# A change to a kernel

A Trainium2 kernel in Tile for eight cores. Each change is traced through the code before it is run; then its result is given, and at the end why.

## The inputs

From the reference program:

~~~python
kernel_name = 'mk_adaln_d1_jaxref_r4_e2a5cf'
~~~

The reference program's inputs, by name, type and shape, before any split over the cores:

~~~text
L0_attn_hidden_states: bfloat16 [4, 1024, 256]
L0_attn_Wq: bfloat16 [1024, 256]
L0_attn_Wk: bfloat16 [1024, 256]
L0_attn_Wv: bfloat16 [1024, 256]
L0_attn_Wa: bfloat16 [16, 256]
L0_attn_ba: bfloat16 [16]
L0_attn_Wb: bfloat16 [16, 256]
L0_attn_bb: bfloat16 [16]
L0_attn_conv_q_w: bfloat16 [1024, 1, 4]
L0_attn_conv_q_b: bfloat16 [1024]
L0_attn_conv_k_w: bfloat16 [1024, 1, 4]
L0_attn_conv_k_b: bfloat16 [1024]
L0_attn_conv_v_w: bfloat16 [1024, 1, 4]
L0_attn_conv_v_b: bfloat16 [1024]
L0_attn_Wg: bfloat16 [1024, 256]
L0_attn_bg: bfloat16 [1024]
L0_attn_Wo: bfloat16 [256, 1024]
L0_ffn_router_w: bfloat16 [8, 256]
L0_ffn_w1: bfloat16 [8, 512, 256]
L0_ffn_b1: bfloat16 [8, 512]
L0_ffn_w2: bfloat16 [8, 256, 512]
L0_ffn_b2: bfloat16 [8, 256]
L0_c: bfloat16 [4, 256]
L0_wmod: bfloat16 [256, 1536]
~~~

## The kernel

This version passes the check below.

~~~python
from concourse import mybir
import concourse.bass as bass
from concourse.replica_groups import get_hbm_peer
BF = mybir.dt.bfloat16
F32 = mybir.dt.float32
I32 = mybir.dt.int32
U16 = mybir.dt.uint16
ACT = mybir.ActivationFunctionType
ALU = mybir.AluOpType
AX = mybir.AxisListType
def input_shard_spec():
    ab = ("core_a", "core_b")
    return {
        "L0_attn_hidden_states": (ab, None, None),
        "L0_attn_Wq": ("hbm", None),
        "L0_attn_Wk": ("hbm", None),
        "L0_attn_Wv": ("hbm", None),
        "L0_attn_Wg": ("hbm", None),
        "L0_attn_Wa": ("hbm", None),
        "L0_attn_Wb": ("hbm", None),
        "L0_attn_ba": ("hbm",),
        "L0_attn_bb": ("hbm",),
        "L0_attn_conv_q_w": ("hbm", None, None),
        "L0_attn_conv_k_w": ("hbm", None, None),
        "L0_attn_conv_v_w": ("hbm", None, None),
        "L0_attn_conv_q_b": ("hbm",),
        "L0_attn_conv_k_b": ("hbm",),
        "L0_attn_conv_v_b": ("hbm",),
        "L0_attn_bg": ("hbm",),
        "L0_attn_Wo": (None, "hbm"),
        "L0_c": (ab, None),
    }
CLIP = 5.0
THR = 5.0
def kernel(tc, ins, outs):
    nc = tc.nc
    V, S, G, T = nc.vector, nc.scalar, nc.gpsimd, nc.tensor
    pid = nc.partition_id()
    x_in = ins["L0_attn_hidden_states"]
    NC_, NP, CH = 16, 4, 64
    U = NC_ * NP
    import contextlib
    es = contextlib.ExitStack()
    cst = es.enter_context(tc.sbuf_pool(name="cst", bufs=1))
    big = es.enter_context(tc.sbuf_pool(name="big", bufs=1))
    wk = es.enter_context(tc.sbuf_pool(name="wk", bufs=2))
    ps = es.enter_context(tc.psum_pool(name="ps", bufs=1))
    def psum(shape, dt=F32, tag="pt"):
        t = ps.tile([128, 512], F32, name=tag, tag=tag, bufs={"pt": 5, "pi": 3}[tag])
        n = 1
        for s in shape[1:]:
            n *= s
        v = t[:] if dt == F32 else t[:].bitcast(dt)
        v = v[:, 0:n]
        if len(shape) == 3:
            v = v.rearrange("p (a b) -> p a b", a=shape[1])
        elif len(shape) == 4:
            v = v.rearrange("p (a b c) -> p a b c", a=shape[1], b=shape[2])
        return v
    def q3(n):
        return ins[f"L0_attn_{n}"].rearrange("(a p) -> a p", p=128)
    crow = cst.tile([2, 128], BF, name="crow")
    nc.scalar.dma_start(out=crow[:], in_=ins["L0_c"][0].rearrange("(a p) -> a p", p=128))
    xt = big.tile([128, 8, 256], BF, name="xt", tag="xt")
    nc.sync.dma_start(out=xt[:, 0:4], in_=x_in[0, 0:512].rearrange("(a p) d -> p a d", p=128))
    wmod = big.tile([128, 2, 1536], BF, name="wmod", tag="sA")
    wmv = ins["L0_wmod"].rearrange("(a p) n -> p a n", p=128)
    nc.sync.dma_start(out=wmod[:, :, 0:512], in_=wmv[:, :, 0:512])
    WT_ = {}
    def load_w(n):
        WT_[n] = big.tile([128, 2, 512], BF, name=f"W{n}T", tag=f"W{n}T")
        nc.sync.dma_start_transpose(out=WT_[n][:], in_=ins[f"L0_attn_W{n}"][:, :])
    load_w("k")
    wab = cst.tile([16, 256], BF, name="wab")
    nc.scalar.dma_start(out=wab[0:8, :], in_=ins["L0_attn_Wa"][:, :])
    nc.scalar.dma_start(out=wab[8:16, :], in_=ins["L0_attn_Wb"][:, :])
    nc.sync.dma_start(out=xt[:, 4:8], in_=x_in[0, 512:1024].rearrange("(a p) d -> p a d", p=128))
    cw = {}
    for n in "kqv":
        cw[n] = cst.tile([128, 4, 4], BF, name=f"cw{n}")
    def load_cw(n):
        nc.sync.dma_start(out=cw[n][:], in_=ins[f"L0_attn_conv_{n}_w"].rearrange("(a p) o k -> p a (o k)", p=128))
    load_cw("k")
    brow = cst.tile([16, 128], BF, name="brow")
    for i, n in ((1, "conv_k_b"), (0, "conv_q_b"), (2, "conv_v_b"), (3, "bg")):
        nc.sync.dma_start(out=brow[4 * i:4 * i + 4, :], in_=q3(n))
    abb = cst.tile([1, 16], BF, name="abb")
    nc.sync.dma_start(out=abb[:, 0:8], in_=ins["L0_attn_ba"].rearrange("(o a) -> o a", o=1))
    nc.sync.dma_start(out=abb[:, 8:16], in_=ins["L0_attn_bb"].rearrange("(o a) -> o a", o=1))
    load_w("q")
    load_cw("q")
    load_w("v")
    load_cw("v")
    nc.sync.dma_start(out=wmod[:, :, 512:1536], in_=wmv[:, :, 512:1536])
    load_w("g")
    rwn = cst.tile([8, 256], BF, name="rwn")
    nc.sync.dma_start(out=rwn[:], in_=ins["L0_ffn_router_w"][:, :])
    b1n = cst.tile([32, 128], BF, name="b1n")
    nc.sync.dma_start(out=b1n[:], in_=ins["L0_ffn_b1"].rearrange("e (a p) -> (e a) p", p=128))
    b2n = cst.tile([8, 256], BF, name="b2n")
    nc.sync.dma_start(out=b2n[:], in_=ins["L0_ffn_b2"][:, :])
    hfi = pid % 2
    xo = []
    for h in range(2):
        xo.append(big.tile([128, 2, 256], BF, name=f"xo{h}"))
        nc.sync.dma_start(out=xo[h][:], in_=x_in[0, bass.ds(hfi * 256 + h * 512, 256), :].rearrange("(a p) d -> p a d", p=128))
    WoT = big.tile([128, 4, 256], BF, name="WoT")
    nc.sync.dma_start_transpose(out=WoT[:], in_=ins["L0_attn_Wo"][:, :])
    w1T = big.tile([128, 8, 2, 512], BF, name="w1T")
    w2a = big.tile([128, 4, 4, 256], BF, name="w2a")
    for e in range(8):
        nc.sync.dma_start_transpose(out=w1T[:, e], in_=ins["L0_ffn_w1"][e])
        if e < 4:
            nc.sync.dma_start_transpose(out=w2a[:, e], in_=ins["L0_ffn_w2"][e])
    w2T = [w2a, None]
    ident = cst.tile([128, 128], BF, name="ident")
    V.memset(ident[:], 0.0)
    G.affine_select(out=ident[:], in_=ident[:], compare_op=ALU.not_equal, fill=1.0, base=0,
                    pattern=[[-1, 128]], channel_multiplier=1)
    identf = cst.tile([128, 128], F32, name="identf")
    V.tensor_copy(identf[:], ident[:])
    id2 = cst.tile([128, 64], BF, name="id2")
    V.tensor_tensor(id2[:], ident[:, 0:64], ident[:, 64:128], op=ALU.add)
    ones = cst.tile([128, 64], BF, name="ones")
    V.memset(ones[:], 1.0)
    zer = cst.tile([128, 64], F32, name="zer")
    V.memset(zer[:], 0.0)
    epsc = cst.tile([128, 1], F32, name="epsc")
    V.memset(epsc[:], 1e-5)
    stmp = cst.tile([128, 32], BF, name="stmp")
    G.memset(stmp[:], 1.0)
    G.affine_select(out=stmp[:], in_=stmp[:], compare_op=ALU.is_ge, fill=0.0, base=0,
                    pattern=[[-4, 32]], channel_multiplier=1)
    G.affine_select(out=stmp[:], in_=stmp[:], compare_op=ALU.is_ge, fill=0.0, base=3,
                    pattern=[[4, 32]], channel_multiplier=-1)
    selc = cst.tile([128, 16], BF, name="selc")
    G.tensor_tensor(selc[:], stmp[:, 0:16], stmp[:, 16:32], op=ALU.add)
    dm = cst.tile([128, 4], F32, name="dm")
    V.tensor_reduce(dm[:], identf[:].rearrange("p (k a) -> p a k", a=4), axis=AX.X, op=ALU.add)
    e63 = cst.tile([128, 2, 64], F32, name="e63")
    V.tensor_copy(e63[:, 0], identf[:, 63:64].to_broadcast([128, 64]))
    V.tensor_copy(e63[:, 1], identf[:, 127:128].to_broadcast([128, 64]))
    def transp(dst, src, rows, cols):
        p = psum([128, rows], BF)
        T.transpose(p[0:cols, 0:rows], src, ident[0:rows, 0:rows])
        V.tensor_copy(dst, p[0:cols, 0:rows])
    cT = cst.tile([128, 2], BF, name="cT")
    csil = cst.tile([2, 128], BF, name="csil")
    S.activation(csil[:], crow[:], ACT.Silu)
    p = psum([128, 2], BF)
    T.transpose(p[:, 0:2], csil[:], ident[0:2, 0:2])
    S.copy(cT[:], p[:, 0:2])
    modc = cst.tile([128, 8], F32, name="modc")
    def mod_cols(i0, whichs):
        mp = psum([128, 4])
        for w_i, which in enumerate(whichs):
            for dt_ in range(2):
                col = which * 256 + dt_ * 128
                for kt in range(2):
                    T.matmul(mp[:, w_i * 2 + dt_:w_i * 2 + dt_ + 1], wmod[:, kt, col:col + 128], cT[:, kt:kt + 1],
                             start=(kt == 0), stop=(kt == 1))
        V.tensor_copy(modc[:, i0:i0 + 4], mp)
        V.tensor_scalar(modc[:, i0 + 2:i0 + 4], modc[:, i0 + 2:i0 + 4], 1.0, None, ALU.add)
    mod_cols(0, [0, 1])
    def layernorm_g(src, nt, dstT, off, sh_i, sc_i):
        mv = wk.tile([128, 8, 2], F32, name="mv")
        for t in range(nt):
            b6 = wk.tile([128, 6], F32, name="b6")
            V.bn_stats(b6[:], src[:, t])
            V.bn_aggr(mv[:, t], b6[:])
        rs = wk.tile([128, 8], F32, name="rs")
        S.activation(rs[:, 0:nt], mv[:, 0:nt, 1], ACT.Sqrt, bias=epsc[:])
        V.reciprocal(rs[:, 0:nt], rs[:, 0:nt])
        h0s = []
        for t in range(nt):
            h0 = wk.tile([128, 256], BF, name="h0", bufs=4)
            V.tensor_scalar(h0[:], src[:, t], mv[:, t, 0:1], rs[:, t:t + 1], ALU.subtract, ALU.mult)
            h0s.append(h0)
        yield
        for t in range(nt):
            h0 = h0s[t]
            p = psum([128, 2, 128], BF)
            for kt in range(2):
                T.transpose(p[:, kt], h0[:, kt * 128:(kt + 1) * 128], ident[:])
            for kt in range(2):
                dst = dstT[:, kt, off + t * 128:off + (t + 1) * 128]
                if kt == 0:
                    S.activation(dst, p[:, kt], ACT.Identity,
                                 bias=modc[:, sh_i + kt:sh_i + kt + 1], scale=modc[:, sc_i + kt:sc_i + kt + 1])
                else:
                    V.tensor_scalar(dst, p[:, kt], modc[:, sc_i + kt:sc_i + kt + 1], modc[:, sh_i + kt:sh_i + kt + 1],
                                    ALU.mult, ALU.add)
    def layernorm_T(*a):
        for _ in layernorm_g(*a):
            pass
    hT = big.tile([128, 2, 1024], BF, name="hT", tag="hT")
    layernorm_T(xt[:, 0:4], 4, hT, 0, 0, 2)
    bcol = cst.tile([128, 16], F32, name="bcol")
    transp(bcol[:], brow[:], 16, 128)
    wabT = cst.tile([128, 2, 2, 2, 4], BF, name="wabT")
    for kt in range(2):
        p = psum([128, 16], BF)
        T.transpose(p[:, 0:16], wab[:, kt * 128:(kt + 1) * 128], ident[0:16, 0:16])
        V.tensor_copy(wabT[:, kt].rearrange("p r a q -> p a q r"), p[:, 0:16].rearrange("p (a q r) -> p a q r", a=2, r=2))
    abbp = cst.tile([1, 2, 2, 4], BF, name="abbp")
    V.tensor_copy(abbp[:].rearrange("p r a q -> p a q r"), abb[:].rearrange("p (a q r) -> p a q r", a=2, r=2))
    KQ = [big.tile([128, 4, 2, 512], BF, name=f"KQ_{h}", tag=f"KQ{h}") for h in range(2)]
    vT = [big.tile([128, 4, 512], BF, name=f"vT_{h}", tag=f"vT{h}") for h in range(2)]
    gT = big.tile([128, 4, 1024], BF, name="gT")
    uT = {}
    for n, tg in (("k", "NG1"), ("q", "BP1"), ("v", "MQ1")):
        uT[n] = big.tile([128, 4, 1028], BF, name=f"u{n}", tag=tg)
        V.memset(uT[n][:, :, 0:3], 0.0)
    dst_of = {"k": lambda ct, hf: KQ[hf][:, ct, 0], "q": lambda ct, hf: KQ[hf][:, ct, 1], "v": lambda ct, hf: vT[hf][:, ct]}
    bi_of = {"q": 0, "k": 1, "v": 2}
    nev = [0]
    def proj_u(n, ct, hf):
        p = psum([128, 512])
        for kt in range(2):
            T.matmul(p, WT_[n][:, kt, ct * 128:(ct + 1) * 128], hT[:, kt, hf * 512:(hf + 1) * 512],
                     start=(kt == 0), stop=(kt == 1))
        d = uT[n][:, ct, 3 + hf * 512:3 + (hf + 1) * 512]
        if hf == 1 or (n == "k" and ct % 2 == 1):
            S.copy(d, p)
        else:
            V.tensor_copy(d, p)
    def make_dg(n):
        dgs = []
        dga = big.tile([128, 4, 4, 128], BF, name=f"dg{n}", tag={"k": "X", "v": "UW", "q": "Y"}[n])
        for ct in range(4):
            dg = dga[:, ct]
            G.tensor_tensor(dg, ident[:].unsqueeze(1).to_broadcast([128, 4, 128]),
                            cw[n][:, ct].unsqueeze(2).to_broadcast([128, 4, 128]), op=ALU.mult)
            dgs.append(dg)
        return dgs
    def conv(n, dgs, ct, hf):
        p = psum([128, 512])
        for j in range(4):
            T.matmul(p, dgs[ct][:, j], uT[n][:, ct, hf * 512 + j:hf * 512 + j + 512], start=(j == 0), stop=(j == 3))
        bi = bi_of[n]
        S.activation(dst_of[n](ct, hf), p, ACT.Silu, bias=bcol[:, bi * 4 + ct:bi * 4 + ct + 1])
    def project(n, hfs, dgs):
        tiles = [(ct, hf) for hf in hfs for ct in range(4)]
        proj_u(n, *tiles[0])
        for i in range(len(tiles)):
            if i + 1 < len(tiles):
                proj_u(n, *tiles[i + 1])
            conv(n, dgs, *tiles[i])
            yield
    def run(g, n=None):
        for i, _ in enumerate(g):
            if n is not None and i + 1 >= n:
                return
    def weave(main, fill, per):
        acc = 0.0
        for _ in main:
            acc += per
            while acc >= 1.0:
                acc -= 1.0
                next(fill, None)
    def chain(*gs):
        for g in gs:
            yield from g
    def project_g(hf):
        for ct in range(4):
            p = psum([128, 512])
            for kt in range(2):
                T.matmul(p, WT_["g"][:, kt, ct * 128:(ct + 1) * 128], hT[:, kt, hf * 512:(hf + 1) * 512],
                         start=(kt == 0), stop=(kt == 1))
            S.activation(gT[:, ct, hf * 512:(hf + 1) * 512], p, ACT.Silu, bias=bcol[:, 12 + ct:13 + ct])
            yield
    dgk = make_dg("k")
    run(project("k", [0], dgk))
    dgq = make_dg("q")
    pq0 = project("q", [0], dgq)
    run(pq0, 1)
    layernorm_T(xt[:, 4:8], 4, hT, 512, 0, 2)
    run(pq0, 1)
    zp = psum([128, 16, 8])
    for r in range(2):
        for c in range(16):
            for kt in range(2):
                T.matmul(zp[r * 64:(r + 1) * 64, c], hT[:, kt, c * 64:(c + 1) * 64], wabT[:, kt, r].rearrange("p a q -> p (a q)"),
                         start=(kt == 0), stop=(kt == 1))
    zb = psum([128, 8])
    for r in range(2):
        T.matmul(zb[r * 64:(r + 1) * 64], ones[0:1, 0:64], abbp[:, r].rearrange("p a q -> p (a q)"), start=True, stop=True)
    zbs = cst.tile([128, 8], F32, name="zbs")
    V.tensor_copy(zbs[:], zb)
    zs = cst.tile([128, 16, 8], F32, name="zs")
    V.tensor_tensor(zs[:], zp, zbs[:].unsqueeze(1).to_broadcast([128, 16, 8]), op=ALU.add)
    ab = cst.tile([128, 16, 2, 4], F32, name="ab")
    S.activation(ab[:], zs[:].rearrange("p c (a q) -> p c a q", a=2), ACT.Sigmoid)
    al2 = cst.tile([128, 2, 16, 4], F32, name="al2")
    aT = cst.tile([128, 2, 64], F32, name="aT")
    aH = cst.tile([128, 2, 64], BF, name="aH")
    Yx = cst.tile([128, 2, 4, 64], BF, name="Yx")
    GT = cst.tile([64, 2, 64], F32, name="GT")
    YG = cst.tile([64, 2, 4, 64], BF, name="YG")
    Gam = cst.tile([128, 64], F32, name="Gam")
    gamh = cst.tile([128, 64], BF, name="gamh")
    gcb = cst.tile([128, 64], F32, name="gcb")
    def alpha_chain():
        V.tensor_copy(al2[:], ab[:, :, 0].unsqueeze(1).to_broadcast([128, 2, 16, 4]))
        yield
        p = psum([128, 128])
        T.transpose(p, al2[:].rearrange("p a c q -> p (a c q)"), identf[:])
        V.tensor_copy(aT[:].rearrange("p a b -> p (a b)"), p)
        V.tensor_copy(aH[:], aT[:])
        V.tensor_tensor(aH[64:128], aT[64:128], aH[64:128], op=ALU.subtract)
        V.memset(aH[:, :, 0:1], 0.0)
        for r in range(2):
            V.tensor_tensor_scan(GT[:, r], aT[0:64, r], zer[0:64], 1.0, ALU.mult, ALU.add)
        yield
        p = psum([128, 64])
        T.transpose(p, GT[:].rearrange("p a b -> p (a b)"), identf[0:64, 0:64])
        V.tensor_copy(Gam[:], p)
        V.tensor_copy(gamh[:], Gam[:])
        yield
        p = psum([128, 64])
        T.matmul(p, e63[:].rearrange("p a b -> p (a b)"), Gam[:], start=True, stop=True)
        V.tensor_copy(gcb[:], p)
        for r in range(2):
            V.tensor_tensor(Yx[:, r], aH[:, r].unsqueeze(1).to_broadcast([128, 4, 64]),
                            dm[:].unsqueeze(2).to_broadcast([128, 4, 64]), op=ALU.mult)
            V.tensor_tensor(YG[:, r], GT[:, r].unsqueeze(1).to_broadcast([64, 4, 64]),
                            dm[0:64].unsqueeze(2).to_broadcast([64, 4, 64]), op=ALU.mult)
        yield
    nrm = cst.tile([128, 64], F32, name="nrm")
    rw = cst.tile([128, 64], F32, name="rw")
    def norms(h):
        n2 = psum([128, 64])
        for ct in range(4):
            ksq = wk.tile([128, 512], BF, name="ksq", tag="kr")
            kk = KQ[h][:, ct, 0]
            G.tensor_tensor(ksq[:], kk, kk, op=ALU.mult)
            for c in range(8):
                for r in range(2):
                    T.matmul(n2[r * 64:(r + 1) * 64, c * 4 + ct:c * 4 + ct + 1],
                             ksq[r * 64:(r + 1) * 64, c * 64:(c + 1) * 64], ones[r * 64:(r + 1) * 64, 0:1],
                             start=True, stop=True)
            yield
        us = slice(h * 32, (h + 1) * 32)
        S.activation(nrm[:, us], n2[:, 0:32], ACT.Sqrt)
        V.tensor_scalar(nrm[:, us], nrm[:, us], 1e-12, None, ALU.max)
        V.reciprocal(rw[:, us], nrm[:, us])
        V.scalar_tensor_tensor(rw[:, us], rw[:, us], -1.0, rw[:, us], ALU.mult, ALU.mult)
        V.tensor_scalar(nrm[:, us], nrm[:, us], -1.0, None, ALU.mult)
        rv = rw[:, us].rearrange("p (c q) -> p c q", q=4)
        V.tensor_tensor(rv, rv, ab[:, h * 8:(h + 1) * 8, 1], op=ALU.mult)
    zm = {}
    LV = [2, 4, 8, 16, 32]
    mtmp = cst.tile([128, 64], BF, name="mtmp")
    for m in LV:
        mtmp = wk.tile([128, 64], BF, name="mtmp")
        G.memset(mtmp[:], 1.0)
        nb = 64 // m
        v = mtmp[:].rearrange("p (b c) -> p b c", c=m)
        G.affine_select(out=v, in_=v, compare_op=ALU.is_ge, fill=0.0, base=-m,
                        pattern=[[-2 * m, nb], [0, m]], channel_multiplier=1)
        G.affine_select(out=v, in_=v, compare_op=ALU.is_ge, fill=0.0, base=2 * m - 1,
                        pattern=[[2 * m, nb], [0, m]], channel_multiplier=-1)
        z = cst.tile([128, 32], BF, name=f"zm{m}")
        G.tensor_tensor(z[:], mtmp[:, 0:32], mtmp[:, 32:64], op=ALU.add)
        zm[m] = z
    ym = cst.tile([128, 64], BF, name="ym")
    ymt = wk.tile([128, 2, 32, 2], BF, name="ymt")
    G.memset(ymt[:], 0.0)
    yv = ymt[:].rearrange("p a b e -> p (a b) e")
    G.affine_select(out=yv[:, :, 1], in_=yv[:, :, 1], compare_op=ALU.not_equal, fill=1.0, base=0,
                    pattern=[[-2, 64]], channel_multiplier=1)
    G.tensor_tensor(ym[:].rearrange("p (b e) -> p b e", e=2), ymt[:, 0], ymt[:, 1], op=ALU.add)
    BP, NG, MQ, Dh, AB = ([None, None] for _ in range(5))
    kap = cst.tile([128, 64], F32, name="kap")
    kqd = [nc.dram_tensor(f"kqd{h}", [128, 4, 2, 512], BF) for h in range(2)]
    def gram(h):
        BP[h] = big.tile([128, 32, 3, 64], BF, name=f"BP_{h}", tag=f"BP{h}")
        NG[h] = big.tile([128, 32, 2, 64], BF, name=f"NG_{h}", tag=f"NG{h}")
        MQ[h] = big.tile([128, 32, 2, 64], BF, name=f"MQ_{h}", tag=f"MQ{h}")
        Dh[h] = big.tile([128, 32, 64], BF, name=f"D_{h}", tag=("xt", "vT0")[h])
        AB[h] = big.tile([128, 32, 2, 64], BF, name=f"AB_{h}", tag=("AB0", "KQ0")[h])
        nc.sync.dma_start(out=kqd[h][:, :, :, :], in_=KQ[h][:])
        for cc in range(4):
            c2 = h * 4 + cc
            ul = slice(cc * 8, cc * 8 + 8)
            ug = slice(c2 * 8, c2 * 8 + 8)
            p = psum([128, 2, 256])
            pg = psum([128, 2, 256])
            for k in range(2):
                c = 2 * c2 + k
                for r in range(2):
                    T.matmul(p[r * 64:(r + 1) * 64, k], selc[:, c:c + 1].to_broadcast([128, 64]), Yx[:, r].rearrange("p a b -> p (a b)"),
                             start=True, stop=True)
                    T.matmul(pg[r * 64:(r + 1) * 64, k], selc[0:64, c:c + 1].to_broadcast([64, 64]), YG[:, r].rearrange("p a b -> p (a b)"),
                             start=True, stop=True)
            dw = wk.tile([128, 8, 64], BF, name="dw")
            G.tensor_tensor(dw[:], id2[:].unsqueeze(1).to_broadcast([128, 8, 64]),
                            rw[:, ug].unsqueeze(2).to_broadcast([128, 8, 64]), op=ALU.mult)
            G.tensor_tensor(MQ[h][:, ul, 1], id2[:].unsqueeze(1).to_broadcast([128, 8, 64]),
                            gcb[:, ug].unsqueeze(2).to_broadcast([128, 8, 64]), op=ALU.mult)
            D = Dh[h][:, ul]
            V.tensor_tensor_scan(D.rearrange("p a b -> p (a b)"), p.rearrange("p a b -> p (a b)"),
                                 dw[:].rearrange("p a b -> p (a b)"), 0.0, ALU.mult, ALU.add)
            for k in range(2):
                c = 2 * c2 + k
                cx = slice((cc * 2 + k) * 64, (cc * 2 + k + 1) * 64)
                g = psum([128, 4, 2, 64])
                for q in range(4):
                    for r in range(2):
                        R = slice(r * 64, (r + 1) * 64)
                        T.matmul(g[R, q], KQ[h][R, q, 0, cx], KQ[h][R, q, :, cx],
                                 start=True, stop=True)
                V.tensor_tensor(BP[h][:, cc * 8 + k * 4:cc * 8 + k * 4 + 4, 0:2], g,
                                D[:, k * 4:(k + 1) * 4].unsqueeze(2).to_broadcast([128, 4, 2, 64]), op=ALU.mult)
            for k in range(2):
                c = 2 * c2 + k
                V.tensor_tensor(MQ[h][:, cc * 8 + k * 4:cc * 8 + k * 4 + 4, 0], KQ[h][:, :, 1, (cc * 2 + k) * 64:(cc * 2 + k + 1) * 64],
                                pg[:, k].rearrange("p (q t) -> p q t", q=4), op=ALU.mult)
            pk = psum([128, 8, 64], BF)
            pv = psum([128, 8, 64], BF)
            for k in range(2):
                cx = slice((cc * 2 + k) * 64, (cc * 2 + k + 1) * 64)
                for q in range(4):
                    for r in range(2):
                        R = slice(r * 64, (r + 1) * 64)
                        T.transpose(pk[R, k * 4 + q], KQ[h][R, q, 0, cx], ident[R, R])
                        T.transpose(pv[R, k * 4 + q], vT[h][R, q, cx], ident[R, R])
            kr = wk.tile([128, 8, 64], BF, name="kr")
            S.copy(kr[:], pk)
            S.activation(AB[h][:, ul, 1], pk, ACT.Abs)
            V.tensor_reduce(kap[:, ug], AB[h][:, ul, 1], axis=AX.X, op=ALU.max)
            V.tensor_tensor(BP[h][:, ul, 2], pk, D[:, :, 63:64].to_broadcast([128, 8, 64]), op=ALU.mult)
            G.tensor_tensor(NG[h][:, ul, 1], kr[:], gamh[:, ug].unsqueeze(2).to_broadcast([128, 8, 64]), op=ALU.mult)
            V.tensor_tensor(NG[h][:, ul, 0], pv, nrm[:, ug].unsqueeze(2).to_broadcast([128, 8, 64]), op=ALU.mult)
            yield
    ZB = {}
    Ys_ = [None, None]
    def halves(t, hh, m):
        return t.rearrange("p u (b h c) -> p u b h c", h=2, c=m)[:, :, :, hh]
    def inverse(h):
        X = big.tile([128, 32, 64], BF, name="X", tag="X")
        Y = big.tile([128, 32, 64], BF, name="Y", tag="Y")
        for gi in range(4):
            us = slice(gi * 8, gi * 8 + 8)
            G.tensor_tensor(Y[:, us], BP[h][:, us, 0], ym[:].unsqueeze(1).to_broadcast([128, 8, 64]), op=ALU.mult)
            V.tensor_tensor(Y[:, us], Y[:, us], id2[:].unsqueeze(1).to_broadcast([128, 8, 64]), op=ALU.add)
        for gi in range(2):
            p = psum([128, 16, 64], BF, tag="pi")
            for u in range(16):
                for r in range(2):
                    R = slice(r * 64, (r + 1) * 64)
                    T.transpose(p[R, u], Y[R, gi * 16 + u], ident[R, R])
            S.copy(X[:, gi * 16:gi * 16 + 16], p)
        def zstep(m, gi):
            us = slice(gi * 16, (gi + 1) * 16)
            Xf = halves(X[:, us], 0, m)
            ZB[m, gi] = big.tile([128, 16, 64], BF, name="ZB", tag="ZB", bufs=4)
            G.tensor_copy(ZB[m, gi][:], id2[:].unsqueeze(1).to_broadcast([128, 16, 64]))
            z = psum([128, 16, 32], tag="pi")
            for u in range(16):
                for r in range(2):
                    R = slice(r * 64, (r + 1) * 64)
                    T.matmul(z[R, u].rearrange("p (b c) -> p b c", c=m), BP[h][R, gi * 16 + u, 0], Xf[R, u],
                             start=True, stop=True)
            Zf = halves(ZB[m, gi][:], 0, m)
            if m == 32:
                V.copy_predicated(Zf[:, :, 0], zm[m][:].bitcast(U16).unsqueeze(1).to_broadcast([128, 16, 32]), z)
            else:
                V.copy_predicated(Zf, zm[m][:].bitcast(U16).rearrange("p (b c) -> p b c", c=m).unsqueeze(1).to_broadcast([128, 16, 32 // m, m]),
                                  z.rearrange("p u (b c) -> p u b c", c=m))
        def upd(m, gi):
            us = slice(gi * 16, (gi + 1) * 16)
            Xf, Ys, Zf = halves(X[:, us], 0, m), halves(Y[:, us], 1, m), halves(ZB[m, gi][:], 0, m)
            px = None
            if m < 32:
                px = psum([128, 16, 32], tag="pi")
                pm = px.rearrange("p u (b c) -> p u b c", c=m)
                for u in range(16):
                    for r in range(2):
                        R = slice(r * 64, (r + 1) * 64)
                        T.matmul(pm[R, u], Y[R, gi * 16 + u], Zf[R, u], start=True, stop=True)
                S.copy(Xf, pm)
            py = psum([128, 16, 32], tag="pi")
            pm = py.rearrange("p u (b c) -> p u b c", c=m)
            for u in range(16):
                for r in range(2):
                    R = slice(r * 64, (r + 1) * 64)
                    T.matmul(pm[R, u], ZB[m, gi][R, u], Ys[R, u], start=True, stop=True)
            S.copy(Ys, pm)
        Ys_[h] = Y
        yield
        zstep(2, 0)
        yield
        for m in LV:
            zstep(m, 1)
            yield
            upd(m, 0)
            yield
            if m < 32:
                zstep(m * 2, 0)
                yield
            upd(m, 1)
            yield
    Sst_ = [None]
    yg = [None, None]
    UWs = [None, None]
    WTs = [None, None]
    def mats(h, Y):
        WTs[h] = big.tile([128, 32, 64], BF, name="WTt", tag=("hT", "X")[h])
        UW = big.tile([128, 32, 2, 64], BF, name="UW", tag="UW")
        UWs[h] = UW
        for gi in range(8):
            p = psum([128, 4, 2, 64])
            for u in range(4):
                for r in range(2):
                    R = slice(r * 64, (r + 1) * 64)
                    T.matmul(p[R, u], Y[R, gi * 4 + u], NG[h][R, gi * 4 + u], start=True, stop=True)
            S.copy(UW[:, gi * 4:gi * 4 + 4], p)
        for gi in range(8):
            p = psum([128, 4, 2, 64])
            for u in range(4):
                for r in range(2):
                    R = slice(r * 64, (r + 1) * 64)
                    T.matmul(p[R, u], UW[R, gi * 4 + u, 1], BP[h][R, gi * 4 + u, 1:3], start=True, stop=True)
            mq = MQ[h][:, gi * 4:gi * 4 + 4]
            V.tensor_tensor(mq, mq, p, op=ALU.add)
    def mats_b(h, Y):
        for gi in range(4):
            p = psum([128, 8, 64])
            for u in range(8):
                for r in range(2):
                    R = slice(r * 64, (r + 1) * 64)
                    T.matmul(p[R, u], NG[h][R, gi * 8 + u, 1], Y[R, gi * 8 + u], start=True, stop=True)
            S.copy(WTs[h][:, gi * 8:gi * 8 + 8], p)
    def scan(h):
        UW = UWs[h]
        Sst = Sst_[0]
        for cl in range(8):
            c = h * 8 + cl
            sp = psum([128, 4, 64])
            for q in range(4):
                for r in range(2):
                    R = slice(r * 64, (r + 1) * 64)
                    u = cl * 4 + q
                    T.matmul(sp[R, q], BP[h][R, u, 2], UW[R, u, 0], start=(q == 0), stop=False, skip_group_check=True)
            for q in range(4):
                for r in range(2):
                    R = slice(r * 64, (r + 1) * 64)
                    u = cl * 4 + q
                    T.matmul(sp[R, q], MQ[h][R, u, 1], Sst[R, c, q], start=False, stop=(q == 3), skip_group_check=True)
            S.copy(Sst[:, c + 1], sp)
            if cl % 2 == 0:
                op = psum([128, 4, 2, 64])
            for q in range(4):
                for r in range(2):
                    R = slice(r * 64, (r + 1) * 64)
                    u = cl * 4 + q
                    T.matmul(op[R, q, cl % 2], Sst[R, c, q], MQ[h][R, u, 0], start=True, stop=False, skip_group_check=True)
                    T.matmul(op[R, q, cl % 2], UW[R, u, 0], BP[h][R, u, 1], start=False, stop=True, skip_group_check=True)
            if cl % 2 == 1:
                ts = slice((c - 1) * 64, (c + 1) * 64)
                tl = slice((cl - 1) * 64, (cl + 1) * 64)
                V.tensor_tensor(yg[h][:, :, tl], op.rearrange("p q k t -> p q (k t)"), gT[:, :, ts], op=ALU.mult)
                bound_up(h, cl // 2)
                if cl > 1:
                    bound_main(h, cl // 2 - 1)
            yield
    onesf = cst.tile([128, 64], F32, name="onesf")
    V.memset(onesf[:], 1.0)
    flags = [None, None]
    bst = [None, None]
    def bound_up(h, cc):
        UW, Sst = UWs[h], Sst_[0]
        if cc == 0:
            bst[h] = (wk.tile([128, 32, 2], F32, name="rc", bufs=1), wk.tile([128, 32], F32, name="smx", bufs=1))
        ul = slice(cc * 8, cc * 8 + 8)
        up = psum([128, 8, 64])
        for r in range(2):
            R = slice(r * 64, (r + 1) * 64)
            T.matmul(up[R], ident[R, R], UW[R, ul, 0], start=True, stop=False, skip_group_check=True)
        for k in range(8):
            for r in range(2):
                R = slice(r * 64, (r + 1) * 64)
                T.matmul(up[R, k], WTs[h][R, cc * 8 + k], Sst[R, h * 8 + cc * 2 + k // 4, k % 4], start=False, stop=(k == 7),
                         skip_group_check=True)
        ua = wk.tile([128, 8, 64], BF, name="ua", tag="kr")
        S.activation(ua[:], up, ACT.Abs)
        mu = wk.tile([128, 8], F32, name="mu")
        V.tensor_reduce(mu[:], ua[:], axis=AX.X, op=ALU.max)
        G.tensor_tensor(AB[h][:, ul, 0], ua[:], kap[:, h * 32 + cc * 8:h * 32 + cc * 8 + 8].unsqueeze(2).to_broadcast([128, 8, 64]),
                        op=ALU.mult)
        G.tensor_tensor(AB[h][:, ul, 1], AB[h][:, ul, 1], mu[:].unsqueeze(2).to_broadcast([128, 8, 64]), op=ALU.mult)
        V.tensor_reduce(bst[h][1][:, ul], Sst[:, h * 8 + cc * 2:h * 8 + cc * 2 + 2].rearrange("p c q i -> p (c q) i"),
                        axis=AX.X, op=ALU.max, apply_absolute_value=True)
    def bound_main(h, cc):
        rc = bst[h][0]
        for j in range(2):
            pb = psum([128, 4, 2, 64])
            for k in range(4):
                u = cc * 8 + j * 4 + k
                for r in range(2):
                    R = slice(r * 64, (r + 1) * 64)
                    T.matmul(pb[R, k], Dh[h][R, u], AB[h][R, u], start=True, stop=True)
            V.tensor_reduce(rc[:, cc * 8 + j * 4:cc * 8 + j * 4 + 4], pb, axis=AX.X, op=ALU.min)
    def bound_end(h):
        us = slice(h * 32, h * 32 + 32)
        rc, sm = bst[h]
        p = psum([128, 128])
        T.transpose(p[0:32], sm[:], identf[:])
        s2 = wk.tile([32, 2], F32, name="s2", bufs=1)
        V.tensor_reduce(s2[:], p[0:32].rearrange("p (r j) -> p r j", r=2), axis=AX.X, op=ALU.max)
        p = psum([128, 32])
        for r in range(2):
            T.matmul(p[r * 64:(r + 1) * 64], s2[:, r:r + 1].to_broadcast([32, 64]), identf[0:32, 0:32], start=True, stop=True)
        tb = wk.tile([128, 32], F32, name="tb", bufs=1)
        V.tensor_tensor(tb[:], p, Gam[:, us], op=ALU.mult)
        V.tensor_tensor(sm[:], rc[:, :, 0], rc[:, :, 1], op=ALU.max)
        V.tensor_tensor(tb[:], tb[:], sm[:], op=ALU.subtract)
        V.tensor_scalar(tb[:], tb[:], THR, 0.5, ALU.is_le, ALU.is_lt)
        bad = wk.tile([128, 8], F32, name="bad", bufs=1)
        V.tensor_reduce(bad[:], tb[:].rearrange("p (c q) -> p c q", q=4), axis=AX.X, op=ALU.add)
        p = psum([128, 8])
        T.matmul(p[0:1], onesf[:, 0:1], bad[:], start=True, stop=True)
        fl = cst.tile([1, 9], F32, name=f"fl{h}")
        V.tensor_copy(fl[:, 0:8], p[0:1])
        V.tensor_reduce(fl[:, 8:9], p[0:1], axis=AX.X, op=ALU.add)
        fli = cst.tile([1, 1], I32, name=f"fli{h}")
        V.tensor_copy(fli[:], fl[:, 8:9])
        flags[h] = (fl, fli)
    def guard(h):
        fl, fli = flags[h]
        Sst = Sst_[0]
        fv = nc.values_load(fli[0:1, 0:1], min_val=0, max_val=65536, skip_runtime_bounds_check_because="a count")
        with tc.If(fv > 0):
            if h == 0:
                s4 = big.tile([128, 2, 2, 4, 64], F32, name="s4", tag="hT")
                sc = [s4[:, 0], s4[:, 1]] + [big.tile([128, 2, 4, 64], F32, name=f"sc{i}", tag=i)[:] for i in ("WqT", "WvT")]
            else:
                sc = [big.tile([128, 2, 4, 64], F32, name=f"sc{i}", tag="ZB", bufs=4)[:] for i in range(4)]
            pA = psum([128, 2, 4, 64])
            pB = psum([128, 4, 64])
            pu, pv = pA[:, 0], pA[:, 1]
            po = pB[:, :, 0]
            sd = big.tile([128, 2, 4, 64], F32, name="sd", tag="att")
            S32, K32 = sc[0][:, 0], sc[0][:, 1]
            Q32, Abc = sc[1][:, 0], sc[1][:, 1]
            Wk, m1 = sc[2][:, 0], sc[2][:, 1]
            z, zmx = sc[3][:, 0], sc[3][:, 1]
            yo, wv = sd[:, 0], sd[:, 1]
            kqt = big.tile([128, 12, 64], BF, name="kqc", tag="WgT")
            kqc = kqt[:, 0:8].rearrange("p (q k) t -> p q k t", k=2)
            dirty = cst.tile([128, 1], F32, name=f"dirty{h}")
            run = cst.tile([1, 1], F32, name=f"run{h}")
            runi = cst.tile([1, 1], I32, name=f"runi{h}")
            V.memset(dirty[:], 0.0)
            with tc.For_i(0, 8) as cl:
                c = cl + h * 8
                V.tensor_tensor(run[:], fl[:, bass.ds(cl, 1)], dirty[0:1], op=ALU.add)
                V.tensor_copy(runi[:], run[:])
                rv = nc.values_load(runi[0:1, 0:1], min_val=0, max_val=65536, skip_runtime_bounds_check_because="a count")
                with tc.If(rv > 0):
                    nc.sync.dma_start(out=kqt[:, 0:8], in_=kqd[h][:, :, :, bass.ds(cl * 64, 64)].rearrange("p q k t -> p (q k) t"))
                    V.tensor_copy(kqt[:, 8:12], NG[h][:, bass.ds(cl * 4, 4), 0])
                    V.tensor_copy(K32, kqc[:, :, 0])
                    V.tensor_copy(Q32, kqc[:, :, 1])
                    V.tensor_copy(S32.unsqueeze(1), Sst[:, bass.ds(c, 1)])
                    V.memset(zmx, 0.0)
                    for src, dst in ((ab[:, bass.ds(c, 1), 0], Abc), (rw[:, bass.ds(c * 4, 4)], Wk)):
                        ac = wv[:, 0, 0:4]
                        V.tensor_copy(ac if dst is Wk else ac.unsqueeze(1), src)
                        V.tensor_tensor(m1, id2[:].unsqueeze(1).to_broadcast([128, 4, 64]),
                                        ac.unsqueeze(2).to_broadcast([128, 4, 64]), op=ALU.mult)
                        p = pB
                        for r in range(2):
                            R = slice(r * 64, (r + 1) * 64)
                            T.matmul(p[R], onesf[R], m1[R], start=True, stop=True)
                        V.tensor_copy(dst, p)
                    V.tensor_tensor(Wk, Wk, K32, op=ALU.mult)
                    with tc.For_i(0, 64) as t:
                        ic = wk.tile([128, 1], BF, name="ic")
                        V.tensor_copy(ic[:], id2[:, bass.ds(t, 1)])
                        kc, qc = wv[:, 0, 0:4], wv[:, 0, 4:8]
                        V.tensor_copy(kc.unsqueeze(2), K32[:, :, bass.ds(t, 1)])
                        V.tensor_copy(qc.unsqueeze(2), Q32[:, :, bass.ds(t, 1)])
                        for r in range(2):
                            R = slice(r * 64, (r + 1) * 64)
                            T.matmul(pv[R], ic[R].to_broadcast([64, 64]), kqt[R, 8:12],
                                     start=True, stop=True)
                            for q in range(4):
                                T.matmul(pu[R, q], kc[R, q:q + 1].to_broadcast([64, 64]), S32[R, q],
                                         start=True, stop=True)
                        V.tensor_tensor(m1, pu, Abc[:, :, bass.ds(t, 1)].to_broadcast([128, 4, 64]), op=ALU.mult)
                        V.tensor_tensor(m1, pv, m1, op=ALU.add)
                        V.tensor_tensor(m1, m1, Wk[:, :, bass.ds(t, 1)].to_broadcast([128, 4, 64]), op=ALU.mult)
                        V.tensor_tensor(z, S32, Abc[:, :, bass.ds(t, 1)].to_broadcast([128, 4, 64]), op=ALU.mult)
                        V.tensor_tensor(z, z, m1, op=ALU.add)
                        V.tensor_scalar(S32, z, CLIP, -CLIP, ALU.min, ALU.max)
                        V.tensor_tensor(z, z, z, op=ALU.mult)
                        V.tensor_tensor(zmx, zmx, z, op=ALU.max)
                        for r in range(2):
                            R = slice(r * 64, (r + 1) * 64)
                            for q in range(4):
                                T.matmul(po[R, q:q + 1], S32[R, q], qc[R, q:q + 1], start=True, stop=True)
                        V.tensor_copy(yo[:, :, bass.ds(t, 1)], po.unsqueeze(2))
                    V.tensor_copy(Sst[:, bass.ds(c + 1, 1)], S32.unsqueeze(1))
                    V.tensor_tensor(yg[h][:, :, bass.ds(cl * 64, 64)], yo, gT[:, :, bass.ds(c * 64, 64)], op=ALU.mult)
                    V.tensor_scalar(zmx, zmx, CLIP * CLIP, None, ALU.is_gt)
                    zr = wv[:, 0, 0:1]
                    V.tensor_reduce(zr, zmx.rearrange("p q i -> p (q i)"), axis=AX.X, op=ALU.add)
                    p = pB[:, 0, 0:1]
                    T.matmul(p[0:1], onesf[:, 0:1], zr, start=True, stop=True)
                    V.tensor_tensor(dirty[0:1], dirty[0:1], p[0:1], op=ALU.add)
    hx = pid % 2
    atts, rcv, obs = [None] * 2, [None] * 2, [None] * 2
    def attn_out(h):
        att = big.tile([128, 4, 256], BF, name=f"att{h}", tag="att")
        atts[h] = att
        rcv[h] = big.tile([128, 2, 256], BF, name=f"rcv{h}", tag="WkT")
        with tc.collective(replica_groups=[list(range(8))], shared_outs=[rcv[h][:]], sems=1, alternate_barrier_sems=True) as cc:
            for t in range(4):
                p = psum([128, 256])
                for q in range(4):
                    T.matmul(p, yg[h][:, q, t * 128:(t + 1) * 128], WoT[:, q], start=(q == 0), stop=(q == 3))
                V.tensor_tensor(att[:, t], p, gate[:, 0], op=ALU.mult)
            for arm in tc.SwitchCoreId([mybir.EngineType.Pool], n=128):
                par = arm.logical & 1
                peer = get_hbm_peer(arm.pa)
                cc.remote_dma(rcv[h][:], att[:, 2 - 2 * par:4 - 2 * par], remote_sem=cc.sems[0], pid=peer.peer_pid,
                              routing_id=peer.peer_routing_id, dma_engine_mask=peer.peer_dma_mask)
            cc.wait_inc(cc.sems[0], 16, acquire=[rcv[h][:]])
        V.tensor_tensor(xo[h][:], xo[h][:], att[:, bass.ds(hx * 2, 2)], op=ALU.add)
    sts = [None, None]
    def moe_a(h):
        x1 = big.tile([128, 2, 256], F32, name="x1", tag=("WqT", "WgT")[h])
        V.tensor_tensor(x1[:], xo[h][:], rcv[h][:], op=ALU.add)
        if h == 0:
            h2T = big.tile([128, 2, 256], BF, name="h2T", tag="WvT")
        else:
            h2T = big.tile([128, 2, 256], BF, name="h2T", tag="ZB", bufs=4)
        for _ in layernorm_g(x1, 2, h2T, 0, 4, 6):
            yield
        yield
        lp = psum([128, 2, 8])
        for t in range(2):
            for kt in range(2):
                T.matmul(lp[:, t], h2T[:, kt, t * 128:(t + 1) * 128], rwT[:, kt], start=(kt == 0), stop=(kt == 1))
        lg = wk.tile([128, 2, 8], F32, name="lg")
        V.tensor_copy(lg[:], lp)
        m8 = wk.tile([128, 2, 8], F32, name="m8")
        for t in range(2):
            V.max(m8[:, t], lg[:, t])
        msk = wk.tile([128, 2, 8], F32, name="msk")
        V.tensor_tensor(msk[:], lg[:], m8[:, :, 1:2].to_broadcast([128, 2, 8]), op=ALU.is_ge)
        V.tensor_tensor(lg[:], lg[:], m8[:, :, 0:1].to_broadcast([128, 2, 8]), op=ALU.subtract)
        S.activation(lg[:], lg[:], ACT.Exp)
        V.tensor_tensor(lg[:], lg[:], msk[:], op=ALU.mult)
        sm = wk.tile([128, 2], F32, name="sm")
        V.tensor_reduce(sm[:], lg[:], axis=AX.X, op=ALU.add)
        V.reciprocal(sm[:], sm[:])
        cmb = wk.tile([128, 2, 8], BF, name="cmb")
        V.tensor_tensor(cmb[:], lg[:], sm[:].unsqueeze(2).to_broadcast([128, 2, 8]), op=ALU.mult)
        st = dict(h=h, x1=x1, h2T=h2T, mids={})
        sts[h] = st
        moe_w1(st, 0)
        yield
        moe_w1(st, 1)
        combT = wk.tile([8, 256], BF, name="combT")
        p = psum([128, 2, 128], BF)
        for t in range(2):
            T.transpose(p[0:8, t], cmb[:, t], ident[:])
        V.tensor_copy(combT[:], p[0:8].rearrange("p a b -> p (a b)"))
        cbc = big.tile([128, 8, 256], BF, name="cbc", tag=("hT", "Y")[h])
        st["cbc"], st["combT"] = cbc, combT
        cb_pair(st, 0)
        fo = st["fo"] = [psum([128, 256], tag=("pt", "pi")[h]) for _ in range(2)]
        for t in range(2):
            T.matmul(fo[t], combT[:, t * 128:(t + 1) * 128], b2n[:], start=True, stop=False)
        yield
    def cb_pair(st, e):
        p = psum([128, 2, 256])
        for k in range(2):
            T.matmul(p[:, k], ident[0:8, e + k:e + k + 1].to_broadcast([8, 128]), st["combT"][:], start=True, stop=True)
        V.tensor_copy(st["cbc"][:, e:e + 2], p)
    def moe_w1(st, i):
        e, fp = i // 2, i % 2
        h2T = st["h2T"]
        p = psum([128, 2, 256])
        mid = st["mids"][i] = wk.tile([128, 2, 256], BF, name="mid", bufs=4)
        for f in range(2):
            ft = fp * 2 + f
            for kt in range(2):
                T.matmul(p[:, f], w1T[:, e, kt, ft * 128:(ft + 1) * 128], h2T[:, kt], start=(kt == 0), stop=(kt == 1))
        for f in range(2):
            ft = fp * 2 + f
            S.activation(mid[:, f], p[:, f], ACT.Gelu, bias=b1c[:, e * 4 + ft:e * 4 + ft + 1])
    def moe_e(h):
        st = sts[h]
        cbc, fo = st["cbc"], st["fo"]
        for i in range(16):
            e, fp = i // 2, i % 2
            mid = st["mids"].pop(i)
            V.tensor_tensor(mid[:], mid[:], cbc[:, e].unsqueeze(1).to_broadcast([128, 2, 256]), op=ALU.mult)
            if i + 2 < 16:
                moe_w1(st, i + 2)
            if e % 2 == 0 and e < 6 and fp == 1:
                cb_pair(st, e + 2)
            for f in range(2):
                ft = fp * 2 + f
                for t in range(2):
                    T.matmul(fo[t], mid[:, f, t * 128:(t + 1) * 128], w2T[e // 4][:, e % 4, ft], start=False,
                             stop=(e == 7 and ft == 3))
            yield
    def moe_b(h):
        st = sts[h]
        x1, fo = st["x1"], st["fo"]
        ob = big.tile([128, 2, 256], BF, name=f"ob{h}")
        for t in range(2):
            tmp = wk.tile([128, 256], F32, name="ftmp")
            V.tensor_tensor(tmp[:], fo[t], gate[:, 1], op=ALU.mult)
            V.tensor_tensor(ob[:, t], tmp[:], x1[:, t], op=ALU.add)
        obs[h] = ob
    def gather(h):
        ev = big.tile([128, 8, 2, 256], BF, name=f"ev{h}", tag=("NG0", "MQ0")[h])
        with tc.collective(replica_groups=[list(range(8))], shared_outs=[ev[:]], sems=1, alternate_barrier_sems=True) as cc:
            n = cc.remote_dma_broadcast_einops(ev[:], obs[h][:], remote_sem=cc.sems[0], repeat="R p a d -> S p R a d")
            cc.wait_inc(cc.sems[0], n, acquire=[ev[:]])
        o = outs[0].rearrange("b (h f a p) d -> h b p f a d", h=2, f=2, a=2)
        for b in range(4):
            eng = nc.sync if h == 0 or b % 2 == 0 else nc.scalar
            eng.dma_start(out=o[h, b], in_=ev[:, 2 * b:2 * b + 2])
    dgv = make_dg("v")
    pv0 = project("v", [0], dgv)
    al = alpha_chain()
    next(al)
    qv0 = chain(pq0, pv0)
    weave(norms(0), qv0, 1.0)
    weave(al, qv0, 1.0)
    run(qv0)
    weave(gram(0), chain(project("k", [1], dgk), project("q", [1], dgq), project("v", [1], dgv)), 3.0)
    run(norms(1))
    def gr1g():
        pg = chain(project_g(0), project_g(1))
        for _ in gram(1):
            yield
            next(pg, None)
            yield
            next(pg, None)
            yield
        yield from pg
    fl0 = gr1g()
    weave(inverse(0), fl0, 0.6)
    run(fl0)
    mats(0, Ys_[0])
    mats_b(0, Ys_[0])
    mod_cols(4, [3, 4])
    b1c = cst.tile([128, 32], F32, name="b1c")
    transp(b1c[:], b1n[:], 32, 128)
    rwT = cst.tile([128, 2, 8], BF, name="rwT")
    for kt in range(2):
        transp(rwT[:, kt], rwn[:, kt * 128:(kt + 1) * 128], 8, 128)
    gate = cst.tile([128, 2, 256], F32, name="gate")
    for i, which in enumerate([2, 5]):
        p = psum([128, 256])
        for kt in range(2):
            T.matmul(p, cT[:, kt:kt + 1].to_broadcast([128, 128]), wmod[:, kt, which * 256:(which + 1) * 256],
                     start=(kt == 0), stop=(kt == 1))
        sg = wk.tile([128, 256], F32, name="sg", tag="ftmp")
        V.tensor_scalar(sg[:], p, 0.0, 2.0, ALU.is_ge, ALU.mult)
        V.tensor_scalar(sg[:], sg[:], -1.0, None, ALU.add)
        S.activation(gate[:, i], p, ACT.Abs)
        V.tensor_scalar(gate[:, i], gate[:, i], 0.25, None, ALU.max)
        V.tensor_tensor(gate[:, i], gate[:, i], sg[:], op=ALU.mult)
    Sst = big.tile([128, 17, 4, 64], BF, name="Sst", tag="sA")
    Sst_[0] = Sst
    V.memset(Sst[:, 0], 0.0)
    yg[0] = big.tile([128, 4, 512], BF, name="yg0", tag="vT1")
    inv1 = inverse(1)
    weave(scan(0), inv1, 1.0)
    bound_main(0, 3)
    bound_end(0)
    w2T[1] = big.tile([128, 4, 4, 256], BF, name="w2b", tag="KQ1")
    for e in range(4, 8):
        nc.sync.dma_start_transpose(out=w2T[1][:, e - 4], in_=ins["L0_ffn_w2"][e])
    run(inv1, 5)
    guard(0)
    attn_out(0)
    run(inv1, 3)
    weave(moe_a(0), inv1, 1.0)
    m0 = moe_e(0)
    weave(inv1, m0, 1.0)
    yg[1] = big.tile([128, 4, 512], BF, name="yg1", tag="xt")
    mats(1, Ys_[1])
    mats_b(1, Ys_[1])
    weave(scan(1), m0, 0.5)
    bound_main(1, 3)
    bound_end(1)
    run(m0, 2)
    guard(1)
    attn_out(1)
    run(m0, 4)
    weave(moe_a(1), m0, 1.0)
    run(m0)
    moe_b(0)
    m1 = moe_e(1)
    run(m1, 2)
    gather(0)
    run(m1)
    moe_b(1)
    gather(1)
    es.close()
~~~

## The check

Each version is built for the chip and then run in the instruction-level simulator with its race detector on. The run must end, and the outputs must be finite and agree with the reference within bounds. A version can fail by a data race, a semaphore race, a deadlock, NaN or inf, wrong values, a read of memory that it has not written, or a refusal by the build. The simulator fills memory that was never written with NaN and refuses most reads of bytes that still belong to an earlier tile. Tile gives a tile its slot at its first write; tiles of one tag take their slots in the order in which the code first writes them, while other ready work may be reordered; a deadlock over slots is found when the kernel is built. The race detector takes semaphore waits and drains, with what follows from them, as order. Queue order serves between TensorE's matmuls and transposes, except in the row-tile case below; on another engine it does not order a compute instruction's write after an earlier compute instruction's read, whatever the distance. It also counts as data races, when nothing orders them, two engines on one PSUM bank and 32-partition quadrant, reads included; two matmuls from different row tiles of one tiling mode into one bank and quadrant; and two Pool instructions in which different Q7 cores both read or both write the same 16 partitions, the cores being counted from each operand's start partition. A wait on an engine's compute instruction covers its earlier compute instructions. Most reads of SBUF or PSUM bytes last written under another tensor's name are refused, padding included.

## Change 1, to the kernel above

~~~diff
--- before.py
+++ after.py
@@ -251,6 +251,11 @@
         for i, _ in enumerate(g):
             if n is not None and i + 1 >= n:
                 return
+    def run_n(g, n):
+        for _ in range(n):
+            if next(g, 1) == 1:
+                return
+            yield
     def weave(main, fill, per):
         acc = 0.0
         for _ in main:
@@ -506,7 +511,11 @@
     UWs = [None, None]
     WTs = [None, None]
     def mats(h, Y):
-        WTs[h] = big.tile([128, 32, 64], BF, name="WTt", tag=("hT", "X")[h])
+        if h == 0:
+            WTs[h] = [big.tile([128, 16, 64], BF, name=f"WT{i}", tag=i) for i in ("WkT", "WqT")]
+        else:
+            wt = big.tile([128, 32, 64], BF, name="WTt", tag="X")
+            WTs[h] = [wt[:, 0:16], wt[:, 16:32]]
         UW = big.tile([128, 32, 2, 64], BF, name="UW", tag="UW")
         UWs[h] = UW
         for gi in range(8):
@@ -531,7 +540,7 @@
                 for r in range(2):
                     R = slice(r * 64, (r + 1) * 64)
                     T.matmul(p[R, u], NG[h][R, gi * 8 + u, 1], Y[R, gi * 8 + u], start=True, stop=True)
-            S.copy(WTs[h][:, gi * 8:gi * 8 + 8], p)
+            S.copy(WTs[h][gi // 2][:, gi % 2 * 8:gi % 2 * 8 + 8], p)
     def scan(h):
         UW = UWs[h]
         Sst = Sst_[0]
@@ -581,7 +590,7 @@
         for k in range(8):
             for r in range(2):
                 R = slice(r * 64, (r + 1) * 64)
-                T.matmul(up[R, k], WTs[h][R, cc * 8 + k], Sst[R, h * 8 + cc * 2 + k // 4, k % 4], start=False, stop=(k == 7),
+                T.matmul(up[R, k], WTs[h][cc // 2][R, cc % 2 * 8 + k], Sst[R, h * 8 + cc * 2 + k // 4, k % 4], start=False, stop=(k == 7),
                          skip_group_check=True)
         ua = wk.tile([128, 8, 64], BF, name="ua", tag="kr")
         S.activation(ua[:], up, ACT.Abs)
@@ -836,20 +845,21 @@
     weave(norms(0), qv0, 1.0)
     weave(al, qv0, 1.0)
     run(qv0)
-    weave(gram(0), chain(project("k", [1], dgk), project("q", [1], dgq), project("v", [1], dgv)), 3.0)
-    run(norms(1))
-    def gr1g():
-        pg = chain(project_g(0), project_g(1))
-        for _ in gram(1):
-            yield
-            next(pg, None)
-            yield
-            next(pg, None)
-            yield
-        yield from pg
-    fl0 = gr1g()
-    weave(inverse(0), fl0, 0.6)
+    def alt(a, b):
+        a, b = iter(a), iter(b)
+        done = 0
+        while done < 2:
+            done = 0
+            for g in (a, b):
+                if next(g, 1) == 1:
+                    done += 1
+                else:
+                    yield
+    weave(gram(0), chain(project("k", [1], dgk), project("q", [1], dgq)), 2.0)
+    fl0 = chain(alt(norms(1), project("v", [1], dgv)), alt(gram(1), project_g(0)))
+    weave(inverse(0), fl0, 0.8)
     run(fl0)
+    pg1 = project_g(1)
     mats(0, Ys_[0])
     mats_b(0, Ys_[0])
     mod_cols(4, [3, 4])
@@ -881,7 +891,8 @@
     w2T[1] = big.tile([128, 4, 4, 256], BF, name="w2b", tag="KQ1")
     for e in range(4, 8):
         nc.sync.dma_start_transpose(out=w2T[1][:, e - 4], in_=ins["L0_ffn_w2"][e])
-    run(inv1, 5)
+    weave(run_n(inv1, 5), pg1, 0.8)
+    run(pg1)
     guard(0)
     attn_out(0)
     run(inv1, 3)
~~~

### Trace

1. The diff, in order.
 - `run_n`: a new generator that advances `g` n times and yields after each advance.
 - `mats`: `WTs[0]` becomes two `[128,16,64]` bf16 tiles on tags `WkT` and `WqT`, instead of one on `hT`. `WTs[1]` stays one tile on `X`, held as two slices.
 - `mats_b` and `bound_up`: indices change to match.
 - Middle schedule: `project("v",[1])` and `norms(1)` leave the place before `inverse(0)` and join its fill. `project_g(0)` alternates with `gram(1)`. `project_g(1)` becomes `pg1`, emitted after `scan(0)`.
 - `run(inv1, 5)` becomes a weave of `run_n(inv1, 5)` with `pg1`, followed by `run(pg1)`.

2. `run_n`. `next(g, 1) == 1` compares None with 1 while `g` lives, so it yields; at exhaustion it returns. `weave` consumes five yields, and its sixth call ends the loop without touching `inv1`. The old `run(inv1, 5)` returned when i+1 = 5, also after five advances. `inv1` stands at the same point, and the later `run(inv1, 3)` is unaffected.

3. Sizes and indices of `WTs`. A `[128,16,64]` bf16 tile takes 2048 bytes per partition. The weight tile on that tag is `[128, 2, 512]` bf16, also 2048, so no slot grows.
 Write side: gi=0 gives part 0, columns 0..8; gi=1 part 0, 8..16; gi=2 part 1, 0..8; gi=3 part 1, 8..16.
 Read side, `WTs[h][cc // 2][R, cc % 2 * 8 + k]`: cc=0 reads part 0, 0..7; cc=1 part 0, 8..15; cc=3 part 1, 8..15. The old index cc*8+k equals 16*(cc//2) + 8*(cc%2) + k. For h=1 the parts are slices, and slicing a slice is already used in `dgs[ct][:, j]`. Every element read was written by `S.copy` under the same tile name.

4. Are `WkT` and `WqT` free when `mats_b(0)` writes them? Their holders are the k and q weights, last read in `proj_u` for half 1. The weave over `gram(0)` has per = 2.0 and four main yields, so eight advances. `project("k",[1])` has four yields and `project("q",[1])` four. The fifth advance ends the k generator and reaches q's first yield; the eighth stops just after q's last `conv`. Nothing of k or q remains unemitted, so both weights are dead.

5. The same count decides tags `X` and `Y`, held by `dgk` and `dgq`. `inverse(0)` first writes its `Y` and `X` after this weave, when all eight half-1 convs have been issued. The count of eight is exact, so no conv is left behind to read `dgk` or `dgq` later.

6. Later holders of `WkT`: `rcv[0]`, written by a peer core. Can a peer write land while `bound_up` still reads part 0 through TensorE? Those reads are emitted in `scan(0)`, before `attn_out(0)`. `rcv[h]` is named in `shared_outs=[rcv[h][:]]` of the collective, and the kernel already reuses slots with recent local readers this way: `rcv[1]` follows `rcv[0]`, and `ev0` on `NG0` follows a tile read by the matmuls of `mats`. How the collective signals readiness is in lines not printed; what is printed gives the new tenant no different standing.

7. Later holders of `WqT`: `scWqT` in `guard(0)`, then `x1` in `moe_a(0)`. The last read of part 1 is `bound_up(0, 3)`, inside `scan(0)`, which is exhausted before `guard(0)`. First-write order on the tag is Wq, WT, sc, x1, the order of the code.

8. `alt`. Each pass tries both generators and stops when both are exhausted in one pass. For `norms(1)` with `project("v",[1])`, four passes give eight yields. In the fifth, `norms` runs its tail (`nrm`, `rw`) and v ends, so done = 2. Only then does `chain` start `gram(1)`. So `rw`, `nrm` and all of `vT[1]` are written before `gram(1)` reads them.

9. Tags that `gram(1)` takes: `NG1` and `BP1` (held by `uT` k and q, finished in step 4), `MQ1` (held by `uT["v"]`, last read in the fifth pass or earlier), `vT0` and `KQ0` (read in `gram(0)`, exhausted). `UW`, held by `dgv`, is first written again in `mats(0)`, after `run(fl0)`. Each old tenant's readers precede the new tenant's first writer.

10. PSUM. `n2` in `norms(1)` keeps one of five `pt` slots over eight `project` tiles. Project tiles are released as soon as they are evacuated, so four slots suffice; `weave(norms(0), qv0, 1.0)` has the same shape. `inverse` draws on `pi`, a separate tag with three slots. `gram(1)` with `project_g(0)` adds short-lived `pt` tiles, none waiting on a later one. No cycle appears. Row tiles r=0 and r=1 write partitions 0-63 and 64-127, separate quadrants; the Trainium skill counts bank collisions per bank and quadrant.

11. Fill count. `inverse` yields 2 + 4×4 + 3 = 21 times; 21 × 0.8 = 16.8, giving 16 advances. `fl0` has 8 + 4 + 4 = 16 yields, and `run(fl0)` covers any tail.

12. `pg1` and `hT`. `project_g(1)` reads `hT` and `WgT`, and writes `gT` columns 512..1023. With `WTs[0]` off `hT`, the next tenant of `hT` is `s4` in `guard(0)`; the next tenant of `WgT` is `kqt` there. `run(pg1)` stands before `guard(0)`, so a rounding in 5 × 0.8 cannot leave a step behind.
 Does anything read `gT` half 1 sooner? `scan(0)` uses ts = (c-1)*64..(c+1)*64 with c ≤ 7, that is columns 0..511, written by `project_g(0)` in `fl0`. `scan(1)` and `guard(1)` come later. The dynamic read in `guard(0)` finds all of `gT` written.

13. `vT1` and `KQ1`: `yg[0]` takes `vT1` after `gram(1)` has read `vT[1]`; `w2b` takes `KQ1` after `gram(1)` and `norms(1)`. Both remain after `run(fl0)`.

14. Weighing. No value changes, no slot grows, and each moved producer stays ahead of its consumer. The riskiest new access is `WTs[0]` on `WkT` and `WqT` ahead of the remotely written `rcv[0]`; `shared_outs=[rcv[h][:]]` closes it, with `bound_up` exhausted earlier. The other delicate place, `hT`, is closed by `run(pg1)` before `guard(0)`. The forecast is that the version passes.

Verdict before the run: it passes the check (chance of passing: 88 in 100).

### Result

The version passed the check.

## Why change 1 passed

A near version deadlocked:

~~~text
concourse.bass_interp.DeadlockException: Deadlock detected!
Tile WTt_2582 (needed by I-2761, InstTensorCopy from kernel.py::539) is waiting for a slot of tag 'hT' of pool 'big' (bufs=1); all of that tag's slots are held by hT_216.
Tile pt_3072 (needed by I-3073, InstMatmult from kernel.py::550) is waiting for a slot of tag 'pt' (without tag= or offset=, a tile's tag is its name) of pool 'ps' (bufs=5); all of that tag's slots are held by pt_2744, pt_2762, pt_2780, pt_2798, pt_3010.
If the tiles on a line above must be live at the same time, raise bufs= for their tag or give some of them another tag.
[cut]
~~~

From that version to this one:

~~~diff
--- before.py
+++ after.py
@@ -512,5 +512,9 @@
     WTs = [None, None]
     def mats(h, Y):
-        WTs[h] = big.tile([128, 32, 64], BF, name="WTt", tag=("hT", "X")[h])
+        if h == 0:
+            WTs[h] = [big.tile([128, 16, 64], BF, name=f"WT{i}", tag=i) for i in ("WkT", "WqT")]
+        else:
+            wt = big.tile([128, 32, 64], BF, name="WTt", tag="X")
+            WTs[h] = [wt[:, 0:16], wt[:, 16:32]]
         UW = big.tile([128, 32, 2, 64], BF, name="UW", tag="UW")
         UWs[h] = UW
@@ -537,5 +541,5 @@
                     R = slice(r * 64, (r + 1) * 64)
                     T.matmul(p[R, u], NG[h][R, gi * 8 + u, 1], Y[R, gi * 8 + u], start=True, stop=True)
-            S.copy(WTs[h][:, gi * 8:gi * 8 + 8], p)
+            S.copy(WTs[h][gi // 2][:, gi % 2 * 8:gi % 2 * 8 + 8], p)
     def scan(h):
         UW = UWs[h]
@@ -587,5 +591,5 @@
             for r in range(2):
                 R = slice(r * 64, (r + 1) * 64)
-                T.matmul(up[R, k], WTs[h][R, cc * 8 + k], Sst[R, h * 8 + cc * 2 + k // 4, k % 4], start=False, stop=(k == 7),
+                T.matmul(up[R, k], WTs[h][cc // 2][R, cc % 2 * 8 + k], Sst[R, h * 8 + cc * 2 + k // 4, k % 4], start=False, stop=(k == 7),
                          skip_group_check=True)
         ua = wk.tile([128, 8, 64], BF, name="ua", tag="kr")
@@ -888,9 +892,9 @@
     for e in range(4, 8):
         nc.sync.dma_start_transpose(out=w2T[1][:, e - 4], in_=ins["L0_ffn_w2"][e])
-    weave(run_n(inv1, 5), pg1, 0.4)
+    weave(run_n(inv1, 5), pg1, 0.8)
+    run(pg1)
     guard(0)
     attn_out(0)
-    weave(run_n(inv1, 3), pg1, 1.0)
-    run(pg1)
+    run(inv1, 3)
     weave(moe_a(0), inv1, 1.0)
     m0 = moe_e(0)
~~~

The weakest place is `hT`. `pg1 = project_g(1)` still reads `hT[:, kt, hf * 512:(hf + 1) * 512]` after `scan(0)`, while `mats_b(0)` runs before it. The line that keeps this right is `for i in ("WkT", "WqT")`: both weights are dead after the eight fill advances beside `gram(0)`, so the copies into `WTs[0]` wait for nothing still to be emitted.

The near version left `WTt` on `("hT", "X")[h]`. Its message says `WTt_2582`, needed by the copy I-2761, waits for a slot of `hT` held by `hT_216`. The ids `pt_2744`, `pt_2762`, `pt_2780` and `pt_2798` step by 18, which is one tile, 16 matmuls and one copy, and I-2761 is the first of those copies: they are the four `mats_b` results not yet copied out. Counted on through the code, `pt_3010` is `up` of `bound_up(0, 0)`, whose matmuls read `WTs[0]` and so wait for those copies. The five fill all `pt` slots, so the matmul I-3073, the first of the third pass (`cl` = 2) of `scan(0)`, stalls. The last `hT` readers need later `pt` tiles, so the cycle closes.

The rule comes from the task's statement and the message: a slot is taken at the first write, in code order per tag, after every accessor of the old tile. In the original kernel the two `next(pg, None)` calls per step of `gram(1)`, eight in all within `fl0`, put those reads before `mats(0)`.

The last hunk matters too. `s4` on `hT` and `kqt` on `WgT` in `guard(0)` stood ahead of the near version's `run(pg1)`; that cycle by itself is not run.

On a chip. No chip run of this version is shown, and a pass in the simulator leaves that open.

The trace in hindsight. The forecast was right. Step 12 decided it: it tied `hT` and `WgT` to `pg1`, and closed both with the tag move and `run(pg1)` before `guard(0)`; step 4 showed the new tags free. The recount gives 8 advances beside `gram(0)`, 21 yields of `inverse`, 16 yields of `fl0` and 2048 bytes per half of `WTs[0]`. Step 14 ranked the peer's write into `rcv[0]` above `hT`, though the near run broke at `hT`. Step 6 rested on unprinted lines of the collective; the pass settles that doubt for the simulator only. Step 10's `pt` doubt is settled, since the build found no cycle.

To carry over. When a reader of a single-slot tile is moved later in the emission order, list every later tenant of that tag and check that its first write comes after the moved read. Count also the PSUM slots that stay held while such a write waits.
